# A change to a kernel

A Trainium2 kernel in raw Bass. Each change is traced through the code before it is run; then its result is given, and at the end why.

## The inputs

The reference program's inputs, by name, type and shape:

~~~text
x: float32 [8, 100, 256]
ctx_512: float32 [8, 361, 128]
L0_attn_Wk: float32 [256, 256]
L0_attn_bk: float32 [256]
L0_attn_Wv: float32 [256, 1024]
L0_attn_bv: float32 [1024]
L0_attn_Wf: float32 [1024, 256]
L0_attn_bf: float32 [256]
L0_xattn_Wq: float32 [256, 256]
L0_xattn_bq: float32 [256]
L0_xattn_Wk: float32 [128, 256]
L0_xattn_bk: float32 [256]
L0_xattn_Wv: float32 [128, 256]
L0_xattn_bv: float32 [256]
L0_ffn_W_shared: float32 [256, 256]
L0_ffn_b_shared: float32 [256]
L0_ffn_W_experts: float32 [8, 256, 256]
L0_ffn_b_experts: float32 [8, 256]
L0_ffn_W_router: float32 [8, 256]
L0_ffn_b_router: float32 [8]
L1_attn_w_qkv: float32 [768, 256]
L1_attn_w_proj: float32 [256, 256]
L1_attn_b_proj: float32 [256]
L1_xattn_Wq: float32 [256, 256]
L1_xattn_bq: float32 [256]
L1_xattn_Wk: float32 [128, 256]
L1_xattn_bk: float32 [256]
L1_xattn_Wv: float32 [128, 256]
L1_xattn_bv: float32 [256]
L1_xattn_Wo: float32 [256, 256]
L1_xattn_bo: float32 [256]
L1_ffn_centroids: float32 [8, 256]
L1_ffn_routing_bias: float32 [8]
L1_ffn_Wfc_r: float32 [8, 1024, 256]
L1_ffn_Wproj_r: float32 [8, 256, 1024]
L1_ffn_Wfc_sh: float32 [2, 1024, 256]
L1_ffn_Wproj_sh: float32 [2, 256, 1024]
L2_attn_w_qkv: float32 [256, 768]
L2_attn_b_qkv: float32 [768]
L2_attn_w_proj: float32 [256, 256]
L2_attn_b_proj: float32 [256]
L2_xattn_Wq: float32 [256, 1024]
L2_xattn_Wk: float32 [128, 1024]
L2_xattn_Wv: float32 [128, 1024]
L2_xattn_Wo: float32 [1024, 256]
L2_xattn_bo: float32 [256]
L2_ffn_w1_w: float32 [1024, 256]
L2_ffn_w1_s: float32 [1024]
L2_ffn_w2_w: float32 [1024, 256]
L2_ffn_w2_s: float32 [1024]
L2_ffn_h1_w: float32 [1024, 1024]
L2_ffn_h1_s: float32 [1024]
L2_ffn_h2_w: float32 [1024, 1024]
L2_ffn_h2_s: float32 [1024]
L2_ffn_w3_w: float32 [256, 1024]
L2_ffn_w3_s: float32 [256]
L3_attn_Wq: float32 [256, 256]
L3_attn_Wk: float32 [256, 64]
L3_attn_Wv: float32 [256, 64]
L3_attn_Wo: float32 [256, 256]
L3_xattn_Wq: float32 [256, 256]
L3_xattn_Wkv: float32 [512, 128]
L3_xattn_Wo: float32 [256, 256]
L3_ffn_gru_w_ih: float32 [3072, 256]
L3_ffn_gru_w_hh: float32 [3072, 1024]
L3_ffn_expr_w: float32 [1024, 256]
L3_ffn_ctx_w: float32 [1024, 256]
L3_ffn_ctx_b: float32 [1024]
L3_ffn_gate_w: float32 [8, 512, 256]
L3_ffn_up_w: float32 [8, 512, 256]
L3_ffn_down_w: float32 [8, 256, 512]
L3_ffn_shared_gate_w: float32 [512, 256]
L3_ffn_shared_up_w: float32 [512, 256]
L3_ffn_shared_down_w: float32 [256, 512]
~~~

## The kernel

This version passes the check below. Parts that the changes do not touch are left out, as marked.

~~~python
from contextlib import ExitStack, contextmanager
import numpy as np
import concourse.bass as bass
from concourse import mybir
F32 = mybir.dt.float32
I32 = mybir.dt.int32
ACT = mybir.ActivationFunctionType
ALU = mybir.AluOpType
AX = mybir.AxisListType.X
B, S, D, E = 8, 100, 256, 8
T = B * S
P = 128
C = D // P
NK, KR, KC = 361, 121, 3
NKP = KR * KC
CTX = 128
H = 16
HD = D // H
# ... lines 19 to 21 left out
G, ED = 1024, 128
HALF = T // 2
LAP = 10
LAPS = S // LAP
ROWS = LAP * B
TILES = -(-T // P)
# ... lines 28 to 45 left out
WB, WB_N = packing(
# ... lines 47 to 49 left out
WC, WC_N = packing(
# ... lines 51 to 55 left out
AT_WORK = 21500
AT_PAIRS = 15300
# ... lines 58 to 62 left out
AT_WIH = 37024
ARENA = 43400
assert WB_N + WC_N <= AT_WORK and AT_W12 + 4096 <= ARENA
KINDS = dict(A=("first", "whole", "mixture", "turned", "cross"), B=("causal", "wide"), C=("band", "cross"))
# ... lines 67 to 79 left out
        self.before, self.now = dict(d_evac=2, a_evac=2), {}
        self.lap, self.per, self.parity = None, {}, {"d": 0, "a": 0}
    def add(self, key, n=1):
        self.now[key] = self.now.get(key, 0) + n
        return self.now[key]
# ... lines 85 to 87 left out
        value = self.before.get(key, 0) + n
# ... lines 89 to 92 left out
    def wait(self, key, n):
        self.eng.wait_ge(self.sems[key], self.value(key, n))
    def next(self, key, n=1):
# ... lines 96 to 98 left out
        for key, n in self.now.items():
            self.before[key] = self.before.get(key, 0) + n
        self.now, self.per = {}, per
# ... lines 102 to 106 left out
        for key, n in per.items():
            self.before[key] = self.before.get(key, 0) + laps * n
        self.now, self.lap, self.per = {}, None, {}
def build(nc, dram, out):
    with ExitStack() as ctx:
# ... lines 112 to 115 left out
        X = sb("X", [S, B * D])
        XN = sb("XN", [S, B * D])
        XNT = sb("XNT", [P, C, T])
        const = sb("const_sb", [P, CONST_N])
        arena = sb("arena", [P, ARENA])
        stats = sb("stats", [S, B, 8])
        rstd = sb("rstd", [S, 2 * B])
        idle = sb("idle", [S, 96])
        idle_g = sb("idle_g", [S, 1])
        small = sb("small", [S, 16, B, E])
# ... lines 126 to 131 left out
        banks = ctx.enter_context(nc.psum_tensor("banks", [P, 8, 512], F32))
        turned = scratch("turned", (B, D * S))
        history = scratch("history", (S, B, G))
        xw = scratch("xw", ((S + 2) * B, 3 * G))
        shown = scratch("shown", (T, G))
        top_rows = scratch("top_rows", (T, 2))
        xn_rows = scratch("xn_rows", (T, D))
# ... lines 139 to 151 left out
        ident, ones, ones8 = cst("ident"), cst("ones"), cst("ones8")[0:1, :]
# ... lines 153 to 174 left out
        held_down = block_of(held_at, 4, D)
# ... lines 176 to 182 left out
        at_sort = AT_PAIRS + 3840
        earlier = arena[0:S, at_sort:at_sort + S]
# ... lines 185 to 191 stand in the diff
        rows_f = arena[0:S, at_sort + 428:at_sort + 444].rearrange("p (k b) -> p k b", k=2)
        rows_i = arena[0:S, at_sort + 444:at_sort + 460].bitcast(I32)
        tiles_c = arena[0:1, at_sort + 460:at_sort + 652].rearrange("p (t e) -> p t e", e=E)
# ... lines 195 to 203 stand in the diff
            g0 += n
            return a
# ... lines 206 to 214 left out
        pre_on = arena[:, pre_at:g0]
        assert g0 - pre_at == 2048
# ... lines 217 to 227 stand in the diff
        expr = arena[0:ROWS, AT_WIH + 1024:AT_WIH + 2048]
        prod = arena[0:ROWS, AT_WIH + 2048:AT_WIH + 4096].rearrange("p (i g) -> p i g", i=2)
# ... lines 230 to 268 left out
        h3 = arena[:, 10240:13440].rearrange("p (f t) -> p f t", f=4)
# ... lines 270 to 278 left out
        def common(start):
            a = {}
            a["qA"] = room(4 * T, start).rearrange("p (c t) -> p c t", c=4)
            a["pT"] = room(H * KC * S)
            a["oT"] = room(8 * S)
            a["tops"] = room(4 * P)[0:S].rearrange("p (c n) -> p c n", c=4)
            a["sT"] = room(416)
            a["rec"] = room(13)
            a["R"] = room(416)
            return a
        mem = dict(A=common(WA_USED))
# ... lines 290 to 330 left out
        kW = room(4 * NK).rearrange("p (u k) -> p u k", u=4)
# ... lines 332 to 338 stand in the diff
        vS = room(B * P).rearrange("p (b n) -> p b n", b=B)
# ... lines 340 to 352 left out
            "picked", "placed", "tiles_known", "zero_set", "xt_full", "xt_evac", "y_ready",
# ... lines 354 to 358 left out
        sem = {name: ctx.enter_context(nc.semaphore(name)) for name in names}
        block = ctx.enter_context(nc.Block())
        RING = {"d": 4, "a": 6}
        MARK = {}
# ... lines 363 to 369 left out
        def before(table, ph, i, own=0):
# ... lines 371 to 375 left out
        def norms_before(ph, s, g):
            return 2 * sum(len(kinds) + 1 for p, kinds in KINDS.items() if p < ph) + 2 * s + g
# ... lines 378 to 381 left out
        def columns_of(b, n=1):
            return slice(b * S, (b + n) * S)
# ... lines 384 to 387 left out
        def out_lag(kind):
            return 0 if kind == "mixture" else 2 if kind in ("turned", "first") else 1
# ... lines 390 to 395 stand in the diff
        def strip(j):
            return slice(32 * j, 32 * j + 32)
# ... lines 398 to 406 left out
        def _(pe):
# ... lines 408 to 424 left out
            def tokens(ring, parts, cols, bias=None):
                u, k = open_unit(ring)
                for i, (a, b) in enumerate(parts):
                    last = nc.tensor.matmul(u[0:S, 0:cols], a, b, start=i == 0, stop=bias is None and i == len(parts) - 1)
                if bias is not None:
                    last = nc.tensor.matmul(u[0:S, 0:cols], ones[0:1, 0:S], bias, start=False, stop=True)
                full(ring, last)
                return k
            passed = {}
            def wait(name, value):
                if passed.get(name, 0) < value:
                    pe.wait_ge(sem[name], value)
                    passed[name] = value
            opened, ring, held = [0, 0], [1], []
            def open_m(*key):
                assert key not in UNIT, key
                e = 1 - held[0] if held else 1 - ring[0]
                ring[0] = e
                if opened[e]:
                    wait("m_evac%d" % e, opened[e])
                opened[e] += 1
                UNIT[key] = e, opened[e]
                return banks[:, 6 + e, :], "m_full%d" % e
            def need(*key):
                _, _, evac, value = unit_of(key)
                wait(evac, value)
# ... lines 451 to 464 left out
            def group_work(ph, i, r):
                part = slice(r * P, (r + 1) * P)
                for s, kind in enumerate(KINDS[ph]):
                    for g in range(2):
# ... lines 469 to 507 left out
                        if kind == "mixture":
# ... lines 509 to 516 left out
                            if (at_, r) == (1, 1):
                                wait("gates_ready", g + 1)
                                u, full_ = open_m(ph, s, g, "gT")
                                nc.tensor.transpose(u[:, 0:S], gates4[:, g].rearrange("p b e -> p (b e)"), ident[0:S, 0:S]
# ... lines 521 to 526 stand in the diff
                nc.tensor.matmul(u[:, 0:NK], w[:, c * P:(c + 1) * P], mem[ph]["ctx"][:, i % B, 0:NK], start=True, stop=True
# ... lines 528 to 798 left out
            def stream(ph):
                for i in range(-3, items_of(ph) + 2):
# ... lines 801 to 812 left out
                    for r in range(4):
# ... lines 814 to 819 left out
                        elif r == 0 and past not in (None, "mixture", "wide"):
# ... lines 821 to 840 stand in the diff
                        if kind_of(ph, i - 2) == "turned" and r == 1:
# ... lines 842 to 847 stand in the diff
# ... lines 848 to 889 left out
            def features(w, units):
                for i in units:
                    k = all_features("a", [(w[:, kk, i // 2 * P:i // 2 * P + P], XNT[:, kk, :]) for kk in range(C)], i % 2)
                return n.value("a_full", k)
# ... lines 894 to 907 stand in the diff
# ... lines 908 to 912 left out
                for kk in range(C):
                    rows = pair_x[:, t % 3, kk * P:kk * P + P] if stage == 0 else sorted_x[:, t % 5, kk * P:kk * P + P]
# ... lines 915 to 995 left out
            def token_products(i, w, units):
                rows = min(P, T - i * P)
                for q in range(units):
                    ring = "ad"[q % 2]
                    u, k = open_unit(ring)
                    for kk in range(C):
                        last = nc.tensor.matmul(u[0:rows, :], XNT[:, kk, i * P:i * P + rows], w[:, kk, 512 * q:512 * q + 512], start=kk == 0, stop=kk == C - 1)
                    full(ring, last)
# ... lines 1004 to 1011 stand in the diff
            for j in range(4):
                for kk in range(C):
                    nc.tensor.matmul(u[32 * j:32 * j + 32, 0:256], mean[:, kk, :], cw[:, kk, 256 * j:256 * j + 256],
                                     start=kk == 0, stop=False, skip_group_check=True)
# ... lines 1016 to 1022 stand in the diff
# ... lines 1023 to 1033 left out
                pe.wait_ge(sem["picked"], lap + 1)
# ... lines 1035 to 1088 left out
                gated_features(i)
# ... lines 1090 to 1096 stand in the diff
            turn_pairs(1, 0)
# ... lines 1098 to 1109 left out
        def _(act):
# ... lines 1111 to 1117 left out
            def evac(dst, rows, cols, func=ACT.Copy, scale=1.0):
                nc.scalar.activation(dst, like(dst, take()[0:rows, 0:cols]), func, scale=scale).then_inc(sem["a_evac"], 1)
            def taken(*key):
                u, full_, evac_, value = unit_of(key)
                act.wait_ge(sem[full_], value)
                return u, evac_
            def evacuate(dst, rows, cols, *key, func=ACT.Copy, bias=0.0, scale=1.0):
                u, evac_ = taken(*key)
                nc.scalar.activation(dst, u[0:rows, 0:cols], func, bias=bias, scale=scale).then_inc(sem[evac_], 1)
            def group_work(ph, i, r):
                qA = mem[ph].get("qA")
                for s, kind in enumerate(KINDS[ph]):
                    for g in range(2):
# ... lines 1131 to 1170 left out
                        if kind == "mixture":
                            if (at_, r) == (0, 3):
                                n.wait("gate_d", n.add("gate_d"))
                                nc.scalar.activation(small[:, 12, 0:4, 0], small[:, 11, 0:4, 0], ACT.Exp).then_inc(sem["gate_e"], 1)
                                n.add("gate_e")
                            if (at_, r) == (1, 1):
                                evacuate(gT[:, g, :], P, S, ph, s, g, "gT")
# ... lines 1178 to 1187 stand in the diff
                else:
                    dst, bias = mem[ph]["kX"][:, i % 3, c, :], yk[:, c:c + 1] if ph == "A" else kone[:, :]
                evacuate(dst, P, NK, ph, "kX", i, c, func=ACT.Identity, bias=bias)
            def values_of(ph, i, half):
                lo, hi, rows = ((0, 2, 120), (2, 3, KR))[half]
                u, evac_ = taken(ph, "vX", i, half)
                dst = mem[ph]["vX"][0:rows, i % 2, lo:hi, :].rearrange("p c (h e) -> p c h e", h=H)[:, :, :, 0:HD]
                nc.scalar.activation(dst, u[0:rows, 0:(hi - lo) * D].rearrange("p (c h e) -> p c h e", h=H, e=HD), ACT.Copy
                                     ).then_inc(sem[evac_], 1)
# ... lines 1197 to 1244 left out
            def stream(ph):
                nc.scalar.preload_act_table(ACT.Exp)
                for i in range(-3, items_of(ph) + 2):
# ... lines 1248 to 1255 left out
                    for r in range(4):
# ... lines 1257 to 1266 left out
                        if later == "whole" and r in (1, 2):
# ... lines 1268 to 1273 stand in the diff
                            nc.scalar.activation(XNT[:, :, columns_of(b)], u[:, 0:2 * S].rearrange("p (c q) -> p c q", c=C), ACT.Copy
                                                 ).then_inc(sem[evac_], 1)
                        if kind_of(ph, i - 2) == "turned" and r == 1:
                            u, evac_ = taken(ph, "oR", i - 2)
                            b = (i - 2) % B
                            nc.scalar.activation(XNT[:, :, columns_of(b)], u[:, 0:2 * S].rearrange("p (c q) -> p c q", c=C), ACT.Copy
                                                 ).then_inc(sem[evac_], 1)
# ... lines 1281 to 1322 left out
            for q, (f, half) in enumerate(TWO_HALVES):
                if q == 2:
                    turned_rest()
                if q >= 2:
                    n.wait("d_evac", gated + q - 1)
                u = take()
                nc.scalar.activation(silu2[:, q % 2, :], u[:, 0:HALF], ACT.Silu, scale=s2[:, 0, f:f + 1]
                                     ).then_inc(sem["a_evac"], 1)
            for i in range(16):
                dst = h1T if i < 8 else h0T
                for half in range(2):
                    u = take()
                    nc.scalar.activation(dst[:, i % 8, half * HALF:(half + 1) * HALF], u[:, 0:HALF], ACT.Gelu,
                                         scale=s2[:, 2 + i // 8, i % 8:i % 8 + 1]).then_inc(sem["a_evac"], 1)
# ... lines 1337 to 1350 stand in the diff
                    for c in range(2):
# ... lines 1352 to 1363 left out
                nc.scalar.activation(silu3[:, i % 2, :], u[:, 0:HALF], ACT.Silu).then_inc(sem["a_evac"], 1)
# ... lines 1365 to 1376 left out
        def _(dve):
            n = Count(dve, sem)
            steps = [0]
            def step(ins):
                steps[0] += 1
                ins.then_inc(sem["v_step"], 1)
                dve.wait_ge(sem["v_step"], steps[0])
# ... lines 1384 to 1386 left out
            def signal(key, by=1):
                signals[0] += 1
                nc.vector.memset(idle[:, signals[0]:signals[0] + 1], 0.0).then_inc(sem[key], by)
            @contextmanager
            def laps(count, per):
                dve.sem_clear(sem["v_step"])
# ... lines 1393 to 1396 left out
                    dve.sem_clear(sem["v_step"])
# ... lines 1398 to 1405 left out
                last.then_inc(sem["d_evac"], 1)
# ... lines 1407 to 1410 left out
            def evac(dst, rows, cols):
                emptied(nc.vector.tensor_copy(dst, like(dst, take()[0:rows, 0:cols])))
# ... lines 1413 to 1458 left out
            def taken(*key):
                u, full_, evac_, value = unit_of(key)
                dve.wait_ge(sem[full_], value)
                return u, evac_
            def emptied_now(last, *key):
                _, _, evac_, value = unit_of(key)
                last.then_inc(sem[evac_], 1)
                dve.wait_ge(sem[evac_], value)
# ... lines 1467 to 1474 stand in the diff
                                            ).then_inc(sem["known"], 1)
            rotations = [0]
            def rotated(dst, key, scale, shift):
                rotations[0] += 1
                turn_c, turn_s = turn[:, rotations[0] % 2, 0:4 * S], turn[:, rotations[0] % 2, 4 * S:]
                for part, (name, t) in enumerate((("cos", turn_c), ("sin", turn_s))):
                    u, _ = taken(*key, part)
# ... lines 1482 to 1546 left out
            def divided(ph, i):
# ... lines 1548 to 1554 left out
                elif kind != "turned":
                    u, evac_ = taken(ph, "pv", i)
                    inverse = one_over(ph, u, 16)
                    nc.vector.tensor_tensor(oT[:, 0:4 * S], u[:, 0:4 * S], inverse, ALU.mult).then_inc(sem[evac_], 1)
            def add_out(ph, i):
                u, _ = taken(ph, "out", i)
                xs = X[:, (i % B) * D:(i % B + 1) * D]
# ... lines 1562 to 1567 stand in the diff
                bias = (xbv if whole else ybv).rearrange("p (h e) -> p h e", h=H)
                for m_, c in enumerate(((0, 1), (2,))[half]):
                    rows = (EXACT[c][1] - EXACT[c][0]) if whole else 120 if c < 2 else KR
                    dst = (v1 if whole else mem[ph]["vX"])[0:rows, i % 2, c, :].rearrange("p (h e) -> p h e", h=H)[:, :, 0:HD]
                    last = nc.vector.tensor_tensor(dst, u[0:rows, m_ * D:(m_ + 1) * D].rearrange("p (h e) -> p h e", h=H),
                                                   bias[0:rows], ALU.add)
                last.then_inc(sem[evac_], 1)
# ... lines 1575 to 1626 left out
            def stream(ph):
                for i in range(-3, items_of(ph) + 2):
# ... lines 1629 to 1634 left out
                    for r in range(4):
# ... lines 1636 to 1651 left out
                        if now in ("first", "band", "causal") and r == 1:
                            mask_rows(ph, i, 1)
                            if masked_late:
# ... lines 1655 to 1660 stand in the diff
                            if r == 3:
                                norm_after(ph, i)
# ... lines 1663 to 1668 stand in the diff
                            add_out(ph, i - 2)
# ... lines 1670 to 1680 left out
            nc.vector.memset(stats[:, :, :], 0.0).then_inc(sem["d_evac"], 2)
            nc.vector.memset(small[:, :, :, :], 0.0).then_inc(sem["a_evac"], 2)
# ... lines 1683 to 1692 left out
            for b in range(4):
# ... lines 1694 to 1700 stand in the diff
            step(nc.vector.memset(gates4[:, :, :, :], 1.0))
# ... lines 1702 to 1704 left out
            def norm_rest(ph):
                ready = norms_before(ph, len(KINDS[ph]), 0) + 1
                inverse_root(rstd[:, 4:B], stats[:, 4:B, 7], rstd[:, B + 4:])
                for b in range(4, B):
                    last = nc.vector.tensor_scalar(XN[:, b * D:(b + 1) * D], X[:, b * D:(b + 1) * D], stats[:, b, 6:7],
                                                   rstd[:, b:b + 1], ALU.subtract, ALU.mult)
# ... lines 1711 to 1717 stand in the diff
            def sort_tables():
                rank = cst("rank")[0:S, :]
# ... lines 1720 to 1730 stand in the diff
                step(nc.vector.tensor_copy(count, u[0:S, B * E:B * E + E]))
# ... lines 1732 to 1833 left out
# ... lines 1834 to 1856 stand in the diff
# ... lines 1857 to 1881 left out
                dve.sem_clear(sem["v_step"])
# ... lines 1883 to 1963 left out
                nc.vector.tensor_tensor(work_l[:, 11], work_l[:, 8], work_l[:, 9], ALU.add).then_inc(sem["picked"], 1)
            def lap_placed(lap, bank):
# ... lines 1966 to 1972 left out
                dve.wait_ge(sem["l_sorted"], 32 * lap + (16 * 16 - 32))
# ... lines 1974 to 1976 left out
            with dve.Fori(0, LAP // 2) as t:
# ... lines 1978 to 1984 stand in the diff
            with dve.Fori(1, LAPS) as lap:
                chunk = bass.ds(lap - 1, 1)
                for k in range(LAP):
                    step_of(k % 2, lambda a, b_: (a * LAP // 2) * lap + (a * (k // 2) + b_))
                    if k == 0:
                        dve.wait_ge(sem["l_seen"], 16 * lap)
# ... lines 1991 to 2014 left out
                    if k == 8:
# ... lines 2016 to 2022 stand in the diff
# ... lines 2023 to 2110 left out
        def _(pool):
            steps = [0]
            def step(ins):
                steps[0] += 1
# ... lines 2115 to 2131 stand in the diff
                for u in range(2):
# ... lines 2133 to 2135 left out
            def scatter(stage):
                pool.wait_ge(sem["placed"], stage + 1)
                for b in range(B):
                    for k in range(2):
                        nc.gpsimd.indirect_dma_start(pair_rows[:, :], bass.IndirectOffsetOnAxis(ap=rows_i[:, k * B + b:k * B + b + 1], axis=0),
                                                     XN[:, b * D:(b + 1) * D], None).then_inc(sem["l_sorted"], 16)
# ... lines 2142 to 2156 left out
            pool.wait_ge(sem["ln"], 1)
            norm_group("A", 0, 1)
            pool.wait_ge(sem["ln"], 2)
# ... lines 2160 to 2173 left out
            pool.wait_ge(sem["phase"], 1)
# ... lines 2175 to 2214 left out
        def _(sp):
            def load(dst, name, s, n=16):
                sp.dma_start(dst, dram[name]).then_inc(sem[s], n)
# ... lines 2218 to 2265 left out
            sp.wait_ge(sem["phase"], 1)
# ... lines 2267 to 2276 left out
            sp.dma_start(mem["B"]["ctx"], ctx_rows).then_inc(sem["l_ctxs"], 16)
# ... lines 2278 to 2359 left out
            sp.wait_ge(sem["phase"], 2)
# ... lines 2361 to 2366 left out
            sp.wait_ge(sem["phase"], 3)
# ... lines 2368 to 2372 left out
                sp.dma_start(mem["C"]["ctx"], ctx_rows).then_inc(sem["l_ctxs"], 16)
# ... lines 2374 to 2385 left out
            for i in range(16):
                if i >= 4:
                    sp.wait_ge(sem["a_evac"], MARK["slots"][i - 4])
                sp.dma_start(arena[:, 1024 * (i % 4):1024 * (i % 4) + 1024], hh_[i]).then_inc(sem["l_s%d" % (i % 4)], 16)
# ... lines 2390 to 2444 stand in the diff
            def load_sources(chunk, lap):
                sp.wait_ge(sem["l_sorted"], 32 * lap + (16 * 16 - 32))
                for k in range(2):
                    sp.dma_start(row_src[:, k, 0:D], xn_chunks[chunk].rearrange("o p d -> (o p) d")).then_inc(sem["l_src"], 16)
            sp.wait_ge(sem["l_xnr"], 16)
# ... lines 2450 to 2452 left out
            def lap_transfers(lap, last):
                for i in range(2):
                    sp.wait_ge(sem["l_h%d" % i], 64 * LAP // 2 * lap + 64)
                sp.wait_ge(sem["seen_used"], lap)
                sp.dma_start(seen, seen_rows[bass.ds(lap - 1, 1)].rearrange("o p g -> (o p) g")).then_inc(sem["l_seen"], 16)
                for k in range(LAP - 1 if last else LAP):
# ... lines 2459 to 2467 stand in the diff
            sp.wait_ge(sem["seen_used"], LAPS)
# ... lines 2469 to 2483 left out
                sp.wait_ge(sem["phase"], 5 + g)
# ... lines 2485 to 2587 left out
~~~

## The check

Each version is built for the chip and then run in the instruction-level simulator with its race detector on. The run must end, and the outputs must be finite and agree with the reference within bounds. A version can fail by a data race, a semaphore race, a deadlock, NaN or inf, wrong values, a read of memory that it has not written, or a refusal by the build. The simulator fills memory that was never written with NaN and refuses most reads of bytes that still belong to an earlier tile.

## Change 1, to the kernel above

~~~diff
--- before.py
+++ after.py
@@ -185,7 +185,7 @@
         below = arena[0:S, at_sort + 100:at_sort + 164].rearrange("p (e k) -> p e k", e=E)
         steps_of = arena[0:S, at_sort + 164:at_sort + 172]
         tile_no = arena[0:1, at_sort + 172:at_sort + 196]
-        chosen = arena[0:S, at_sort + 196:at_sort + 260].rearrange("p (b e) -> p b e", b=B)
+        chosen = arena[0:S, at_sort + 700:at_sort + 772].rearrange("p (b e) -> p b e", b=B + 1)
         place = arena[0:S, at_sort + 260:at_sort + 324].rearrange("p (b e) -> p b e", b=B)
         work8 = arena[0:S, at_sort + 324:at_sort + 388].rearrange("p (b e) -> p b e", b=E)
         count8 = arena[0:S, at_sort + 388:at_sort + 428].rearrange("p (k e) -> p k e", e=E)
@@ -195,9 +195,10 @@
         tiles_f = arena[0:1, at_sort + 652:at_sort + 676]
         tiles_i = arena[0:1, at_sort + 676:at_sort + 700].bitcast(I32)
         pair_back = arena[0:S, AT_W12:AT_W12 + 16 * D].rearrange("p (b k d) -> p b k d", b=B, k=2)
-        assert at_sort + 700 <= AT_WORK
+        assert at_sort + 772 <= AT_WORK
         whh = arena[:, 0:24576].rearrange("p (u j g n) -> p u j g n", u=8, j=4, g=3)
         g0 = 24576
+        early_whh = 5
         def gru(n):
             nonlocal g0
             a = arena[:, g0:g0 + n]
@@ -217,11 +218,11 @@
         mean = gru(64).rearrange("p (k q) -> p k q", k=2)
         warm = gru(8)
         xin = gru(2 * 768).rearrange("p (i g n) -> p i g n", i=2, g=3)
-        xw_out_at = g0
-        xw_out = gru(2 * 3072).rearrange("p (i n) -> p i n", i=2)
         cb = gru(1024)
-        assert g0 <= AT_WIH, g0
-        cw = xw_out[:, 1, 0:2048].rearrange("p (k g) -> p k g", k=2)
+        xw_out_at = AT_WIH - 2 * 3072
+        assert g0 <= xw_out_at
+        xw_out = arena[:, xw_out_at:AT_WIH].rearrange("p (i n) -> p i n", i=2)
+        cw = arena[:, 3072 * 4:3072 * 4 + 2048].rearrange("p (k g) -> p k g", k=2)
         wih_flat = arena[:, AT_WIH:AT_WIH + 6144].rearrange("p (k n) -> p k n", k=2)
         ew = pre_on.rearrange("p (k g) -> p k g", k=2)
         seen = arena[0:ROWS, AT_WIH + 0:AT_WIH + 1024]
@@ -332,7 +333,7 @@
         vW = room(2 * KC * 1024).rearrange("p (u c n) -> p u c n", u=2, c=KC)
         qk = room(2 * 8 * 4 * S).rearrange("p (g c t) -> p g c t", g=2, c=8)
         assert at <= AT_WORK2, at
-        mem["C"] = common(AT_WORK)
+        mem["C"] = common(WB_N + WC_N)
         here = mem["C"]
         here["kS"] = room(T)
         turn = room(2 * 8 * S).rearrange("p (u n) -> p u n", u=2)
@@ -390,6 +391,12 @@
         def unit_of(key):
             e, k = UNIT[key]
             return banks[:, 6 + e, :], "m_full%d" % e, "m_evac%d" % e, k
+        def stored(i):
+            return 16 * (i // 2 + 1)
+        def drain_units(i, r):
+            return {(15, r): range(2 * r, 2 * r + 2), (16, 0): range(8, 11), (16, 1): range(11, 14), (16, 2): range(14, 16), (16, 3): range(16, 18)
+                    }.get((i, r), ())
+        DRAINED = 3
         def key_chunk(c):
             return slice(120 * c, 120 * c + KR)
         EXACT = ((0, 121), (121, 241), (241, 361))
@@ -521,6 +528,12 @@
                                                     ).then_inc(sem[full_], 1)
                 if (i, r) == next_at(ph):
                     turn_group(ph, len(KINDS[ph]), 0)
+            def drain_unit(m):
+                i, q = m // 6, m % 6
+                u, full_ = open_m("C", "xw", i, q)
+                for kk in range(C):
+                    last = nc.tensor.matmul(u[:, :], XNT[:, kk, i * P:i * P + P], wih_flat[:, kk, 512 * q:512 * q + 512], start=kk == 0, stop=kk == C - 1)
+                last.then_inc(sem[full_], 1)
             def keys_of(ph, i, c):
                 w = wa("x_wk") if kind_of(ph, i) == "whole" else wa("y_wk") if ph == "A" else wc("x_wk")
                 u, full_ = open_m(ph, "kX", i, c)
@@ -821,20 +834,30 @@
                             weighted_values(ph, i - 1)
                         if now in ("first", "band", "causal") and r < 2:
                             key_rows(ph, i, r)
+                        if then == "first" and r == 0:
+                            score_round(ph, i + 1, 0)
                         if past == "first" and r == 0:
                             weighted_half(ph, i - 1, 1)
-                        if then not in (None, "mixture", "wide") and (r == 0 or then == "cross"):
+                        if then not in (None, "first", "mixture", "wide") and (r == 0 or then == "cross"):
                             score_round(ph, i + 1, r)
                         if now in ("whole", "turned") and r == 1:
                             key_rows(ph, i, 0)
+                        units = list(drain_units(i, r)) if ph == "C" else []
+                        if units[:1] == [0]:
+                            wait("l_gru", 16)
+                            need(ph, "xT", len(KINDS[ph]), 0, 1)
                         if now == "cross":
                             key_rows(ph, i, 2 * r)
+                            if units:
+                                drain_unit(units.pop(0))
                         if later == "cross":
                             keys_of(ph, i + 2, r)
                         if later == "whole" and r in (1, 2):
                             keys_of(ph, i + 2, r - 1)
                         if now == "cross":
                             key_rows(ph, i, 2 * r + 1)
+                        if now == "cross" and units:
+                            drain_unit(units.pop(0))
                         if now == "mixture":
                             for j in ((0,), (1, 2), (3,), (4,))[r]:
                                 expert_pair(ph, i, j)
@@ -842,6 +865,8 @@
                             turn_back(ph, i - 2)
                         if past == "cross" and r == 1 or past in ("band", "causal", "wide") and r == 2:
                             out_product(ph, i - 1)
+                        for m in units:
+                            drain_unit(m)
                         if then in ("cross", "whole") and r in (1, 2):
                             values_of(ph, i + 1, r - 1)
                         if kind_of(ph, i - 2) == "turned" and r == 2:
@@ -894,14 +919,12 @@
             def sort_pairs(stage):
                 pe.wait_ge(sem["picked"], stage + 1)
                 u, _ = open_unit("d")
-                nc.tensor.matmul(u[0:S, 0:B * E], earlier, chosen.rearrange("p b e -> p (b e)"), start=True, stop=False, skip_group_check=True)
-                for b in range(B - 1):
-                    later = u[0:S, (b + 1) * E:B * E].rearrange("p (b e) -> p b e", e=E)
-                    nc.tensor.matmul(later, ones[0:S, 0:S], chosen[:, b, :].unsqueeze(1).to_broadcast([S, B - 1 - b, E]),
-                                     start=False, stop=b == B - 2, skip_group_check=True)
+                nc.tensor.matmul(u[0:S, 0:(B + 1) * E], earlier, chosen.rearrange("p b e -> p (b e)"), start=True, stop=False,
+                                 skip_group_check=True)
                 for b in range(B):
-                    last = nc.tensor.matmul(u[0:S, B * E:B * E + E], ones[0:S, 0:S], chosen[:, b, :], start=b == 0, stop=b == B - 1,
-                                            skip_group_check=True)
+                    later = u[0:S, (b + 1) * E:(B + 1) * E].rearrange("p (b e) -> p b e", e=E)
+                    last = nc.tensor.matmul(later, ones[0:S, 0:S], chosen[:, b, :].unsqueeze(1).to_broadcast([S, B - b, E]),
+                                            start=False, stop=b == B - 1, skip_group_check=True)
                 full("d", last)
             def turn_pairs(stage, t):
                 if stage == 0:
@@ -1004,8 +1027,7 @@
             def input_gates(i):
                 token_products(i, wih_flat, 6)
             MARK["xw"] = {key: n.value(key, n.got(key)) for key in ("d_evac", "a_evac")}
-            pe.wait_ge(sem["l_gru"], 16)
-            input_gates(0)
+            input_gates(DRAINED)
             pe.wait_ge(sem["l_cw"], 32)
             pe.wait_ge(sem["zeroed"], 1)
             u, k = open_unit("d")
@@ -1016,7 +1038,7 @@
                 last = nc.tensor.matmul(u[32 * j:32 * j + 32, 0:256], ones8, cb[0:1, 256 * j:256 * j + 256],
                                         start=False, stop=True, skip_group_check=True)
             full("d", last)
-            for i in range(1, TILES):
+            for i in range(DRAINED + 1, TILES):
                 input_gates(i)
             pe.wait_ge(sem["l_ew"], 16)
             for i in range(TILES):
@@ -1090,7 +1112,7 @@
             MARK["shared3_up"] = n.value("d_full", n.got("d_full"))
             def held_rows(batches):
                 for b in batches:
-                    tokens("d", [(h3[:, f, b:T:B], held_down[:, f, :]) for f in range(4)], D)
+                    tokens("d", [(h3[:, f, columns_of(b)], held_down[:, f, :]) for f in range(4)], D)
             evacuated("d")
             pe.wait_ge(sem["l_held"], 16)
             held_rows(range(4))
@@ -1178,10 +1200,12 @@
                 if (i, r) == next_at(ph):
                     for kk in range(C):
                         u, evac_ = taken(ph, "xT", len(KINDS[ph]), 0, kk)
-                        dst = XNT[:, kk, 0:4 * S].rearrange("p (b s) -> p b s", b=4)
-                        if ph == "C":
-                            dst = XNT[:, kk, :].rearrange("p (s b) -> p b s", b=B)[:, 0:4, :]
-                        nc.scalar.activation(dst, u[:, 0:4 * S].rearrange("p (b s) -> p b s", b=4), ACT.Copy).then_inc(sem[evac_], 1)
+                        nc.scalar.activation(XNT[:, kk, 0:4 * S], u[:, 0:4 * S], ACT.Copy).then_inc(sem[evac_], 1)
+            def drain_unit(m):
+                i, q = m // 6, m % 6
+                if m == 12:
+                    act.wait_ge(sem["xw0"], stored(0))
+                evacuate(xw_out[:, i % 2, 512 * q:512 * q + 512], P, 512, "C", "xw", i, q)
             def keys_of(ph, i, c):
                 if kind_of(ph, i) == "whole":
                     dst, bias = k1[:, i % 2, c, :], wa("x_bk")[:, c:c + 1]
@@ -1268,6 +1292,9 @@
                             keys_of(ph, i + 2, r - 1)
                         if now == "cross":
                             exponentials(ph, i, 2 * r + 1)
+                        for m in drain_units(i, r) if ph == "C" else ():
+                            if m >= 11:
+                                drain_unit(m)
                         if past == "turned" and r == 0:
                             u, evac_ = taken(ph, "pv", i - 1)
                             b = (i - 1) % B
@@ -1337,14 +1364,13 @@
             n.add("d_evac", 16 + 8)
             stream("C")
             for b in range(4, B):
-                evac(XNT[:, :, b:T:B], P, 2 * S)
-            for i in range(2 * TILES):
+                evac(XNT[:, :, columns_of(b)], P, 2 * S)
+            for i in range(DRAINED, 2 * TILES):
                 rows = min(P, T - i % TILES * P)
-                if i >= 2:
-                    act.wait_ge(sem["xw%d" % (i % 2)], 16 * (i // 2))
+                act.wait_ge(sem["xw%d" % (i % 2)], stored(i - 2))
                 for q in (0, 2, 4) if i < TILES else (0,):
                     evac(xw_out[0:rows, i % 2, 512 * q:512 * q + 512], rows, 512)
-            n.add("d_evac", 1 + 4 * TILES)
+            n.add("d_evac", 1 + 4 * TILES - 3 * DRAINED)
             nc.scalar.preload_act_table(ACT.Sigmoid)
             with act.Fori(0, S // 2) as t:
                 for i in range(2):
@@ -1467,8 +1493,9 @@
             def statistics(b):
                 step(nc.vector.bn_stats(stats[:, b, 0:6], X[:, b * D:(b + 1) * D]))
                 step(nc.vector.bn_aggr(stats[:, b, 6:8], stats[:, b, 0:6]))
-                if b % 4 == 3:
-                    x, y = stats[:, b - 3:b + 1, 7], rstd[:, b - 3:b + 1]
+                if b % 4 >= 2:
+                    some = slice(b - 2, b + 1) if b % 4 == 2 else slice(b, b + 1)
+                    x, y = stats[:, some, 7], rstd[:, some]
                     step(nc.vector.tensor_scalar(x, x, EPS, None, ALU.add))
                     step(nc.vector.tensor_scalar(y.bitcast(I32), x.bitcast(I32), 1, None, ALU.arith_shift_right))
                     nc.vector.tensor_scalar(y.bitcast(I32), y.bitcast(I32), -1.0, float(0x5F3759DF), ALU.mult, ALU.add
@@ -1562,6 +1589,10 @@
                 if kind_of(ph, i) == "first":
                     dve.wait_ge(sem["doubled"], i // 4 + 1)
                 emptied_now(nc.vector.tensor_tensor(xs, xs, u[0:S, 0:D], ALU.add), ph, "out", i)
+            def drain_unit(m):
+                i, q = m // 6, m % 6
+                u, evac_ = taken("C", "xw", i, q)
+                nc.vector.tensor_copy(xw_out[:, i % 2, 512 * q:512 * q + 512], u[:, :]).then_inc(sem[evac_], 1)
             def values_of(ph, i, half):
                 whole = kind_of(ph, i) == "whole"
                 u, evac_ = taken(ph, "vX", i, half)
@@ -1655,6 +1686,11 @@
                                 tops_of(ph, i + 1, 0)
                         if then == "turned" and r == 1:
                             scaled(ph, i + 1)
+                        units = [m for m in drain_units(i, r) if m < 11] if ph == "C" else []
+                        if (i, r) == (15, 1):
+                            for m in units:
+                                drain_unit(m)
+                            units = []
                         if now == "mixture":
                             for j in ((0,), (1, 2), (3,), (4,))[r]:
                                 expert_pair(ph, i, j)
@@ -1663,6 +1699,8 @@
                         if past == "cross" and r == 1 or past in ("band", "causal", "wide") and r == 2:
                             add_out(ph, i - 1)
                             norm_after(ph, i - 1)
+                        for m in units:
+                            drain_unit(m)
                         if (then == "whole" or then == "cross" and ph == "A") and r in (1, 2):
                             values_of(ph, i + 1, r - 1)
                         if kind_of(ph, i - 2) == "turned" and r == 2:
@@ -1694,7 +1732,7 @@
                 last = nc.vector.tensor_scalar(XN[:, b * D:(b + 1) * D], X[:, b * D:(b + 1) * D], stats[:, b, 6:7],
                                                rstd[:, b:b + 1], ALU.subtract, ALU.mult)
             last.then_inc(sem["ln"], 1)
-            signal("known")
+            signal("known", 2)
             dve.wait_ge(sem["l_xb"], 16)
             for b in range(4, B):
                 statistics(b)
@@ -1711,7 +1749,7 @@
                 step(last)
                 dve.wait_ge(sem["ln"], ready)
                 signal("ln")
-                signal("known")
+                signal("known", 2)
                 n.add("a_evac", 4)
             def phase_over():
                 signal("phase")
@@ -1720,11 +1758,12 @@
                 nc.vector.tensor_scalar(earlier, cst("causal")[0:S, :], -1.0, None, ALU.is_lt)
                 nc.vector.tensor_tensor(below, rank.unsqueeze(1).to_broadcast([S, E, E]), rank.unsqueeze(2).to_broadcast([S, E, E]), ALU.is_gt)
                 nc.vector.tensor_scalar(steps_of, rank, float(P), -float(P), ALU.mult, ALU.add)
+                nc.vector.memset(chosen[:, B], 0.0)
                 for k in range(3):
                     last = nc.vector.tensor_scalar(tile_no[:, k * E:k * E + E], rank[0:1], -1.0, float(E * (k + 1)), ALU.mult, ALU.add)
                 step(last)
             def pairs_chosen():
-                nc.vector.tensor_tensor(chosen, small[:, 8], small[:, 9], ALU.add).then_inc(sem["picked"], 1)
+                nc.vector.tensor_tensor(chosen[:, 0:B], small[:, 8], small[:, 9], ALU.add).then_inc(sem["picked"], 1)
             def pairs_placed():
                 u = take()
                 count, tiles, first, end, base = (count8[:, k] for k in range(5))
@@ -1834,23 +1873,22 @@
             step(nc.vector.memset(mean[:, :, :], 0.0))
             n.wait("a_evac", n.got("a_evac"))
             for kk in range(C):
-                last = nc.vector.tensor_reduce(mean[:, kk, 0:B], XNT[:, kk, :].rearrange("p (s b) -> p b s", b=B), AX, ALU.add)
+                last = nc.vector.tensor_reduce(mean[:, kk, 0:B], XNT[:, kk, :].rearrange("p (b s) -> p b s", b=B), AX, ALU.add)
             step(last)
             nc.vector.tensor_scalar(mean[:, :, :], mean[:, :, :], 1.0 / S, None, ALU.mult).then_inc(sem["zeroed"], 1)
-            for i in range(2 * TILES):
+            for i in range(DRAINED, 2 * TILES):
                 rows = min(P, T - i % TILES * P)
-                if i >= 2:
-                    dve.wait_ge(sem["xw%d" % (i % 2)], 16 * (i // 2))
+                dve.wait_ge(sem["xw%d" % (i % 2)], stored(i - 2))
                 for q in (1, 3, 5) if i < TILES else (1,):
                     evac(xw_out[0:rows, i % 2, 512 * q:512 * q + 512], rows, 512)
-                if i == 0:
+                if i == DRAINED:
                     emptied(nc.vector.tensor_copy(h[:, 1, :], take()[:, 0:256]))
                     own()
                     step(nc.vector.memset(xin[:, :, :, :], 0.0))
                     signal("h_new", 2)
                     for j in range(2):
                         signal("l_h%d" % j, 64)
-            n.add("a_evac", 4 * TILES)
+            n.add("a_evac", 4 * TILES - 3 * DRAINED)
             for c in range(2):
                 nc.vector.transpose(hT[:, 1, c * P:(c + 1) * P], h[:, 1, c * P:(c + 1) * P]).then_inc(sem["h_turned"], 1)
             dve.sem_clear(sem["v_step"])
@@ -1978,7 +2016,7 @@
                 for i in range(2):
                     step_of(i, lambda a, b_: a * t + b_)
                 settled()
-            dve.wait_ge(sem["l_expr"], 16)
+            dve.wait_ge(sem["l_expr"], 160)
             dots_of(0, slice(0, 1), 0)
             lap_tables()
             settled()
@@ -2016,7 +2054,7 @@
                         pair_sums(2, chunk, 0)
                         lap_placed(lap, 4)
                     if k == 9:
-                        dve.wait_ge(sem["l_expr"], 16 * lap + 16)
+                        dve.wait_ge(sem["l_expr"], 160 * lap + 160)
                         dots_of(0, bass.ds(lap, 1), 1)
                 settled()
             last_lap = slice(LAPS - 1, LAPS)
@@ -2115,17 +2153,17 @@
                 ins.then_inc(sem["g_step"], 1)
                 pool.wait_ge(sem["g_step"], steps[0])
             def norm_group(ph, s, g):
-                pool.wait_ge(sem["known"], norms_before(ph, s, g) + 1)
-                four = slice(4 * g, 4 * g + 4)
-                x, y, t = stats[:, four, 7], rstd[:, four], rstd[:, B + 4 * g:B + 4 * g + 4]
-                for _ in range(3):
-                    step(nc.gpsimd.tensor_tensor(t, y, y, ALU.mult))
-                    step(nc.gpsimd.tensor_tensor(t, t, x, ALU.mult))
-                    step(nc.gpsimd.tensor_scalar(t, t, -0.5, 1.5, ALU.mult, ALU.add))
-                    step(nc.gpsimd.tensor_tensor(y, y, t, ALU.mult))
-                for b in range(4 * g, 4 * g + 4):
-                    last = nc.gpsimd.tensor_scalar(XN[:, b * D:(b + 1) * D], X[:, b * D:(b + 1) * D], stats[:, b, 6:7],
-                                                   rstd[:, b:b + 1], ALU.subtract, ALU.mult)
+                for part, (lo, hi) in enumerate(((4 * g, 4 * g + 3), (4 * g + 3, 4 * g + 4))):
+                    pool.wait_ge(sem["known"], 2 * norms_before(ph, s, g) + part + 1)
+                    x, y, t = stats[:, lo:hi, 7], rstd[:, lo:hi], rstd[:, B + lo:B + hi]
+                    for _ in range(3):
+                        step(nc.gpsimd.tensor_tensor(t, y, y, ALU.mult))
+                        step(nc.gpsimd.tensor_tensor(t, t, x, ALU.mult))
+                        step(nc.gpsimd.tensor_scalar(t, t, -0.5, 1.5, ALU.mult, ALU.add))
+                        step(nc.gpsimd.tensor_tensor(y, y, t, ALU.mult))
+                    for b in range(lo, hi):
+                        last = nc.gpsimd.tensor_scalar(XN[:, b * D:(b + 1) * D], X[:, b * D:(b + 1) * D], stats[:, b, 6:7],
+                                                       rstd[:, b:b + 1], ALU.subtract, ALU.mult)
                 last.then_inc(sem["ln"], 1)
             def presets(ph):
                 step(nc.gpsimd.memset(mem[ph]["vX"], 0.0))
@@ -2390,55 +2428,71 @@
                 if i == 3:
                     load_last_pair()
             load(arena[:, AT_WIH:AT_WIH + 6144], "wih", "l_gru")
-            sp.wait_ge(sem["phase"], 4)
-            sp.wait_ge(sem["ln"], norms_before("C", 2, 1) + 1)
-            sp.dma_start(xn_rows.rearrange("(s b) d -> s (b d)", b=B), XN[:, :]).then_inc(sem["l_xnr"], 16)
-            load(xw_out[:, 1, 0:2048], "ctx_w", "l_cw")
-            load(cb[0:1, :], "ctx_b", "l_cw")
             whh_rows = dram["whh"].rearrange("(v q) (j c n) -> v q j c n", v=4, c=2, n=3072)
-            parts = [(j, c, v) for j in range(4) for c in range(2) for v in range(4)]
+            parts = [(j, c, v) for c in range(2) for v in range(4) for j in range(4) if 4 * c + v != early_whh]
+            parts = [p for p in parts if 4 * p[1] + p[2] != 4] + [p for p in parts if 4 * p[1] + p[2] == 4]
             def load_whh(some):
                 for j, c, v in some:
                     ub = 4 * c + v
                     sp.dma_start(arena[32 * j:32 * j + 32, 3072 * ub:3072 * ub + 3072], whh_rows[v, :, j, c, :]).then_inc(sem["l_whh"], 16)
+            def store_tile(i):
+                to, width = (xw, 3 * G) if i < TILES else (shown, G)
+                at_ = i % TILES * P
+                rows = min(P, T - at_)
+                sp.dma_start(to[at_:at_ + rows, :], xw_out[0:rows, i % 2, 0:width]).then_inc(sem["xw%d" % (i % 2)], 16)
+            for key in (("C", 0, 1, "q", 3, 1), ("C", 1, 1, "q", 3)):
+                _, full_, _, value = unit_of(key)
+                sp.wait_ge(sem[full_], value)
+            load(cw.rearrange("p k g -> p (k g)"), "ctx_w", "l_cw")
+            load_whh([(j, early_whh // 4, early_whh % 4) for j in range(4)])
+            def store_drained(i):
+                for q in (4, 5):
+                    _, _, evac_, value = unit_of(("C", "xw", i, q))
+                    sp.wait_ge(sem[evac_], value)
+                store_tile(i)
+            for i in range(2):
+                store_drained(i)
+            sp.wait_ge(sem["phase"], 4)
+            sp.dma_start(xn_rows.rearrange("(s b) d -> s (b d)", b=B), XN[:, :]).then_inc(sem["l_xnr"], 16)
+            load(cb[0:1, :], "ctx_b", "l_cw")
             by_group = history.rearrange("s b (j u) -> s j b u", j=4)
-            x_rows = xw.rearrange("(s b) (j g u) -> s j b g u", b=B, j=4, g=3)
-            def load_x(row, i):
+            x_rows = [xw[2 * k:T + 2 * k].rearrange("(b s) (j g u) -> s j b g u", b=B, j=4, g=3) for k in range(2)]
+            def load_x(row, i, ahead=0):
                 for j in range(4):
-                    src_ = x_rows[bass.ds(row, 1), j].rearrange("o b g u -> (o b) g u")
+                    src_ = x_rows[ahead][bass.ds(row, 1), j].rearrange("o b g u -> (o b) g u")
                     sp.dma_start(xin[32 * j:32 * j + B, i], src_).then_inc(sem["l_x%d" % i], 16)
             def store_h(row, i):
                 for j in range(4):
                     sp.dma_start(by_group[bass.ds(row, 1), j].rearrange("o b u -> (o b) u"), h[32 * j:32 * j + B, i, :]
                                  ).then_inc(sem["l_h%d" % i], 16)
             seen_rows = history.rearrange("(c s) b g -> c (s b) g", s=LAP)
-            expr_rows = shown.rearrange("(c p) g -> c p g", p=ROWS)
+            expr_rows = shown.rearrange("(b c t) g -> c t b g", b=B, t=LAP)
+            def load_expressions(lap, some):
+                for t in some:
+                    sp.dma_start(expr[B * t:B * t + B], expr_rows[lap, t].rearrange("o b g -> (o b) g")).then_inc(sem["l_expr"], 16)
             load_whh(parts[0:8])
-            for i in range(2 * TILES):
-                rows = min(P, T - i % TILES * P)
-                later = i - TILES + 1
-                sp.wait_ge(sem["a_evac"], MARK["xw"]["a_evac"] + (3 * i + 3 if later <= 0 else 3 * TILES + later))
-                sp.wait_ge(sem["d_evac"], MARK["xw"]["d_evac"] + (3 * i + 3 if later <= 0 else 3 * TILES + later) + (i > 0))
-                if later <= 0:
-                    sp.dma_start(xw[i * P:i * P + rows, :], xw_out[0:rows, i % 2, :]).then_inc(sem["xw%d" % (i % 2)], 16)
-                    load_whh(parts[8 + 4 * i:12 + 4 * i])
-                else:
-                    at_ = (i - TILES) * P
-                    sp.dma_start(shown[at_:at_ + rows, :], xw_out[0:rows, i % 2, 0:G]).then_inc(sem["xw%d" % (i % 2)], 16)
-                if i == 0:
+            store_drained(2)
+            for i in range(DRAINED, 2 * TILES):
+                units = 3 * min(i + 1, TILES) - 3 * DRAINED + max(i + 1 - TILES, 0)
+                sp.wait_ge(sem["a_evac"], MARK["xw"]["a_evac"] + units)
+                sp.wait_ge(sem["d_evac"], MARK["xw"]["d_evac"] + units + (i > DRAINED))
+                store_tile(i)
+                if i < TILES:
+                    load_whh(parts[8 + 5 * (i - DRAINED):13 + 5 * (i - DRAINED)])
+                if i == DRAINED:
                     load(pre_on, "ew", "l_ew")
-                if i == 3:
+                if i == TILES:
                     for k in range(2):
                         load_x(k, k)
             sp.dma_start(xw[T:T + 2 * B, :], xw_out[0:2 * B, 0, :]).then_inc(sem["l_pad"], 16)
             sp.wait_ge(sem["l_pad"], 16)
-            sp.wait_ge(sem["xw0"], 16 * TILES)
-            sp.wait_ge(sem["xw1"], 16 * TILES)
-            sp.dma_start(expr, expr_rows[0]).then_inc(sem["l_expr"], 16)
+            for i in range(2):
+                sp.wait_ge(sem["xw%d" % i], stored(2 * TILES - 2 + i))
+            load_expressions(slice(0, 1), range(LAP))
             def transfers_of(row, i, at_, more=True):
                 sp.wait_ge(sem["n_in"], at_(4, 2 * i + 2))
                 if more:
-                    load_x(row + 2, i)
+                    load_x(row, i, 1)
                 sp.wait_ge(sem["h_new"], at_(4, 2 * i + 4))
                 store_h(row, i)
             xn_chunks = xn_rows.rearrange("(c p) d -> c p d", p=ROWS)
@@ -2459,9 +2513,10 @@
                     transfers_of(LAP * lap + k, k % 2, lambda a, b_: (a * LAP // 2) * lap + (a * (k // 2) + b_), more=not last or k < LAP - 2)
                     if k == 2:
                         load_sources(bass.ds(lap - 1, 1), lap)
-                    if k == LAP // 2:
+                    if k == 4:
                         sp.wait_ge(sem["expr_used"], lap)
-                        sp.dma_start(expr, expr_rows[bass.ds(lap, 1)].rearrange("o p g -> (o p) g")).then_inc(sem["l_expr"], 16)
+                    if 4 <= k < 8:
+                        load_expressions(bass.ds(lap, 1), ((0, 1, 2), (3, 4, 5), (6, 7), (8, 9))[k - 4])
             with sp.Fori(1, LAPS - 1) as lap:
                 lap_transfers(lap, False)
             lap_transfers(LAPS - 1, True)
~~~

### Trace

1. The hunks in order:
- `chosen` gets a ninth block at `at_sort+700..772`.
- The arena moves: `xw_out` to the top, `cw` into slot 4 of `whh`, `early_whh = 5`, and `mem["C"]` starts at `WB_N + WC_N`.
- `stored`, `drain_units`, `DRAINED = 3` are new, with `drain_unit` on PE, ACT and DVE using m banks 6 and 7.
- PE puts `score_round` for "first" ahead of `weighted_half(ph, i - 1, 1)`.
- `sort_pairs` merges its count matmuls.
- Input gates start at tile 3. Phase C `XNT` becomes batch-major, with `held_rows`, `mean`, `x_rows` and `expr_rows` following.
- `known` doubles its counts, and Pool norms split 3+1.
- `l_expr` becomes 160 per lap.
- SP is reordered and its wait on `ln` goes.

2. Sort matmuls. The first writes columns 0:72 with start=True. For b=0, `later` is columns 8:72, eight blocks against a broadcast of B-b = 8. For b=4 it is 40:72, four blocks. For b=7 it is 64:72, one block. Columns 64:72 receive `earlier` times the ninth block plus all eight batches, which is the count. The ninth block is memset in `sort_tables`, and the later `step(last)` and `picked` follow it on DVE. Do has_written bits upset it? One start clears the bank and later ones add, as the Trainium skill's PSUM page states. `at_sort` is 19140, so the end is 19912, under 21500. The old location's neighbours are unaffected.

3. `known`. `statistics` now increments at b%4 of 2 and of 3, two per group. The stand-in signals are by 2. Pool waits `2 * norms_before + part + 1`: for (A,0,1) these are 3 and 4, after the initial 2. The first part reads stats and rstd of lo..lo+2, while DVE still writes only batch lo+3. `step` closes each DVE write before the increment. The last Pool instruction alone raises `ln`; the first part's XN writes precede it on Pool. Is that safe across Q7 cores? Each core owns its partitions and completion needs all of them, so the later instruction finishing on each core follows the earlier one.

4. Tile counts. T=800, so TILES=7. Tiles 0 to 2 need columns 0:384, inside batches 0..3 (0:400), and PE calls `need(ph, "xT", 2, 0, 1)` before unit 0. Units: (15,0..3) take 0..7, then 8..10, 11..13, 14..15, 16..17, which is 18 = 3*6. DVE takes m<11 and ACT m>=11, with no gap. The columns match `512 * q`, one full bank each.

5. Storing drained tiles. `store_drained` waits on q=4 and q=5 only. Tile 0 is all DVE, in order. For tile 1, q=4 is m=10 on DVE and covers m 6..9; q=5 is m=11 on ACT. Tile 2 is all ACT. Buffer reuse: m=12 waits `xw0 >= stored(0)` = 16. Tile 3 waits `stored(1)` = 16 on xw1, tile 4 `stored(2)` = 32, tile 13 `stored(11)` = 96. Only one store per semaphore is ever in flight. The final waits are `stored(12)` = `stored(13)` = 112, seven stores each.

6. Remaining counts. ACT evacuates 3*4 + 7 = 19 = 4*7-9. DVE evacuates 19 plus the `h` copy = 20 = 1+28-9. SP at i=3 waits units = 3. At i=7 units = 21-9+1 = 13, plus 1 on `d_evac`. PE places the `cb` unit after tile 3, and DVE takes `h` after tile 3's three units, so the rings agree.

7. Does `load_x(k, k)` at i=7 read unstored rows? It reads rows 100b+k, at most 701, in tiles 0..5. SP's wait covers ACT's tile 7 evacuation, which waited `xw1 >= 48` (tiles 1, 3, 5), and tile 6's, which waited `xw0 >= 48` (tiles 0, 2, 4). The landed stores are covered. `xin` was zeroed under `step` at tile 3, earlier on DVE. With ahead=1, rows are 100b+s+2 up to 801, below 816; 800 and 801 are pad, written and waited for by `l_pad`.

8. `whh` and `cw`. Slots number 32 parts: four early, 28 in `parts`. The loads are 8, then 5 at each of i=3..6, total 28. Slot 4 comes last, at indices 24..27, so at i=6. By then SP's `d_evac` wait includes the `h` copy, after PE read `cw` at 12288:14336. `cw` cannot be overwritten early. `l_cw` still totals 32. `cb` moves down and the sum g0 falls by 6144 while the limit falls by 6144, so the assert keeps its truth.

9. Do the early writes hit live phase C memory? Slot 5 is 15360:18432 and `xw_out` is 30880:37024. The gate is the last q units of both kinds, as if those weights are what lies there. `common` needs 3200+4800+800+512+416+13+416 = 10157. A start of 18432 ends it at 28589, and any start up to 20723 stays below 30880. `kS`, `turn` and `vS` then cross 30880, but `band` ended with item 7, and their uses as printed suit band. The values of WB_N, WC_N and the places of `kX`, `vX` are left out, so no overlap is shown.

10. m-bank deadlock. At (15,1) PE issues units 2 and 3 before `out_product(14)`, and DVE drains them before `add_out`, matching. At (16,1) `out_product(15)` precedes units 11..13, which ACT drains. At (16,0) DVE takes 8..10 after `divided` work whose products PE issues earlier in the round. Orders agree. The moved `score_round` for "first" precedes `weighted_half(ph, i - 1, 1)`; its bank waits are left out, and printed lines show no cycle.

11. Batch-major consumers. The PE transposes land in `XNT[:, :, columns_of(b)]`, `mean` uses "(b s)", and `held_rows` reads `columns_of(b)` of h3. `expr[8t:8t+8]` gets batches of token t, the old (s b) order. Ten loads give 160; in a lap 3+3+2+2 = 10 loads, done at k=7 before DVE's k=9 wait for 160*lap+160. `xn_rows` still comes from XN as (s b), and `history` is unchanged.

12. The removed `ln` wait. `xn_rows` reads all of XN after `phase >= 4`. `norm_rest` steps its DVE writes and waits `ln >= ready` before later signals. If `phase_over` follows it, both halves are covered; the call order is left out. The `expr_used` wait at k=4 comes after `transfers_of` for k=4, which already loaded x for k=6, so DVE can still progress two steps.

13. Every counted semaphore and layout agrees, and no failure is shown. The riskiest access is the early drain and early `whh` write into the phase C arena. The q-unit `m_full` waits and the lowered `common` start address it, with the exact extents unseen; the removed `ln` wait comes second. The forecast is a pass.

Verdict before the run: it passes the check (chance of passing: 69 in 100).

### Result

The version failed with a data race.

~~~text
RaceCondition: Single-core race (core 0)
WRITE(XN) without proper synchronization with prior op READ(XN) that updates l_xnr to 16, but this WRITE only waited on l_xnr >= 0. The prior op is SDMA packets on HWDGE queue of SP (qSPDynamicHW) engines 0,1,2,3,4,5,6,7,8,9 (#184 on engine 0).
Prior Instruction I-20545 :  SP DMACopy wait:S[phase]>=4 out=[dt.float32@xn_rows_set:[[2048, 100], [1, 2048]]] in=[dt.float32@XN_set:[[2048, 100], [1, 2048]]] queue=qSPDynamicHW mode=Copy oob_is_err=True cce_op=AluOpType.bypass single_packet=False ant_dge_precooked=True  update:S[l_xnr]+=16
Current Instruction I-16997 : DVE TensorScalarPtr wait:S[v_step]>=703 out=[dt.float32@XN_set+1024:[[2048, 100], [1, 256]]] in=[dt.float32@X_set+1024:[[2048, 100], [1, 256]], dt.float32@stats_set+38:[[64, 100], [1, 1]], dt.float32@rstd_set+4:[[16, 100], [1, 1]]] op0=AluOpType.subtract reverse0=False op1=AluOpType.mult reverse1=False apply_transpose=False is_tensor_scalar_addr=False is_scalar_tensor_tensor=False is_tensor_tensor_scan=False negate_second_output=False 
~~~

## Trying a fix

The prior operation is SP's copy of `XN` to `xn_rows`, which waited only on `phase` >= 4. The current one is a DVE write at `XN_set+1024` = 4 * 256, batch 4, with `stats_set+38` = 4 * 8 + 6 and `rstd_set+4`: the first pass of the second loop in `norm_rest`. It waits on `v_step` >= 703 and on no `l_xnr`. So the fourth `phase` signal does not cover `norm_rest("C")`, and the condition in step 12 fails; likely `phase_over` comes first. The change deleted SP's wait on `ln`. The copy must follow both halves: `norms_before("C", 2, 1) + 1` = 18 + 4 + 1 + 1 = 24, which `norm_rest` signals after `step(last)` and after Pool's 23. A DVE wait on `l_xnr` would preserve the wrong order and store old rows.

~~~diff
--- before.py
+++ after.py
@@ -2454,4 +2454,5 @@
                 store_drained(i)
             sp.wait_ge(sem["phase"], 4)
+            sp.wait_ge(sem["ln"], norms_before("C", 2, 1) + 1)
             sp.dma_start(xn_rows.rearrange("(s b) d -> s (b d)", b=B), XN[:, :]).then_inc(sem["l_xnr"], 16)
             load(cb[0:1, :], "ctx_b", "l_cw")
~~~

The wait puts the copy after Pool's first half and DVE's second half. The doubled `known` counts leave `ln` at one increment per group, so 24 is still reached. No deadlock shows: `norm_rest` needs nothing that SP issues after this wait, and the drained tiles 0 and 1 are stored before it. The remaining risk is a second fault hidden later, in the reordered `whh` loads, the batch-major readers or left-out users of `shown`; the printed counts agree. Chance of passing: 82 in 100.

The patched version passed the check.

The run confirms that the restored order ends the race and that no other fault shows; the patched version was not run on a chip. It cures the fault. It holds `load(cb[0:1, :], ...)`, `load_whh(parts[0:8])` and `store_drained(2)` behind `ln`. "second loop in `norm_rest`" is false: it prints one loop. The order of `phase_over` stayed a guess, since its call is left out, and the claim that `norm_rest` needs nothing that SP issues later rested in part on left-out lines.

## Why change 1 failed

Accesses by an engine and a DMA that another engine issues, to the same bytes, at least one of them a write, need a semaphore chain; the rule comes from the code and the message. Before the change SP's wait on `ln` made that chain.

A chip would be harmed too. The engines run independently, as the Trainium skill's overview states, so the copy could store the rows that batches 4 to 7 held in `XN` before `norm_rest`, which `load_sources` later reads through `xn_chunks`.

The trace in hindsight. Step 12 went wrong. It found the removed wait, then wrote "If `phase_over` follows it, both halves are covered", and step 13 turned that condition into a forecast of a pass. No line had been found that puts `phase` 4 after `norm_rest("C")`.

The printed code argued against the assumption. The passing kernel waited for `phase` 4 and then for the `ln` count that `norm_rest` signals last, one above `ready`. A second wait would have had little to do if the first covered the same writes. The new SP lines before the copy wait on `m_full` of the q units and on evacuations of `xw` units. `drain_unit` runs inside the stream, the lines of the q units are left out, and the race shows that neither wait covers `norm_rest`.

Step 13's "Every counted semaphore and layout agrees" is too wide, because the removed `ln` count was never computed. The recounts in steps 3, 6 and 8 hold, and the patched version passed with those counts in place.

To carry over. When a change drops a semaphore wait in front of a DMA, compute its value, find the increment that reaches it, and name the remaining wait, or chain of waits, that covers the same writes. A phase signal counts only if it is shown to follow those writes.
